# A change to a kernel

A Trainium2 kernel in raw Bass for eight cores. Each change is traced through the code before it is run; then its result is given, and at the end why.

## The inputs

From the reference program:

~~~python
kernel_name = 'mk_audio_tower_d1_tok_aud1d768_r4_ddd79c'
~~~

The reference program's inputs, by name, type and shape, before any split over the cores:

~~~text
x: float32 [8, 120000]
L0_tok_conv_w0: float32 [128, 1, 10]
L0_tok_ln_g0: float32 [128]
L0_tok_ln_b0: float32 [128]
L0_tok_conv_w1: float32 [128, 128, 3]
L0_tok_ln_g1: float32 [128]
L0_tok_ln_b1: float32 [128]
L0_tok_conv_w2: float32 [128, 128, 3]
L0_tok_ln_g2: float32 [128]
L0_tok_ln_b2: float32 [128]
L0_tok_conv_w3: float32 [128, 128, 3]
L0_tok_ln_g3: float32 [128]
L0_tok_ln_b3: float32 [128]
L0_tok_conv_w4: float32 [128, 128, 3]
L0_tok_ln_g4: float32 [128]
L0_tok_ln_b4: float32 [128]
L0_tok_conv_w5: float32 [128, 128, 2]
L0_tok_ln_g5: float32 [128]
L0_tok_ln_b5: float32 [128]
L0_tok_conv_w6: float32 [128, 128, 2]
L0_tok_ln_g6: float32 [128]
L0_tok_ln_b6: float32 [128]
L0_tok_fln_g: float32 [128]
L0_tok_fln_b: float32 [128]
L0_tok_proj_w: float32 [128, 192]
L0_tok_proj_b: float32 [192]
L0_attn_w_qkv: float32 [576, 192]
L0_attn_w_proj: float32 [192, 192]
L0_attn_b_proj: float32 [192]
L0_ffn_gate_weight: float32 [8, 192]
L0_ffn_gate_bias: float32 [8]
L0_ffn_w1: float32 [8, 128, 192]
L0_ffn_w2: float32 [8, 192, 128]
L0_ffn_w3: float32 [8, 128, 192]
L0_ffn_sw1: float32 [128, 192]
L0_ffn_sw2: float32 [192, 128]
L0_ffn_sw3: float32 [128, 192]
~~~

## The kernel

This version passes the check below. Parts that the changes do not touch are left out, as marked.

~~~python
import math
from contextlib import ExitStack
import numpy as np
import concourse.bass as bass
from concourse import mybir
f32 = mybir.dt.float32
f16 = mybir.dt.float16
bf16 = mybir.dt.bfloat16
i32 = mybir.dt.int32
ACT = mybir.ActivationFunctionType
ALU = mybir.AluOpType
AX = mybir.AxisListType
CH = 128
BATCH, POS_ALL = 8, 374
CORES = 8
POS = -(-POS_ALL // CORES)
POS_PAD = POS + 1
# ... lines 18 to 22 left out
STEPS = BATCH * POS_PAD * 64 // STEP0
# ... lines 24 to 27 left out
COLS = 512
XROWS = HALF * TAPS[0] * QUAD
SROWS = 3 * TAPS[0] * QUAD
X_LEN = STEP0 * (STEPS + 2) + 8
FRONT_SIZES = {"mask": XROWS, "chunk_sum": 8, "w0": CH, "w0_rows": QUAD * CH, "take_high": 1}
FRONT_COLS = sum(FRONT_SIZES.values())
FRONT_ENDS = np.cumsum(list(FRONT_SIZES.values())).tolist()
FRONT = {name: slice(end - size, end) for (name, size), end in zip(FRONT_SIZES.items(), FRONT_ENDS)}
# ... lines 36 to 40 left out
LAST = {G0: STEPS, G1: STEPS, G2: STEPS, G3: STEPS + 3}
UNITS = [("L0", 6), ("L0", 7), (G2, 0), (G2, 1), ("L0", 0), ("L0", 1), (G0, 0), ("L0", 2), (G0, 1), ("L0", 3),
         (G1, 0), ("L0", 4), (G1, 1), ("L0", 5), (G3, 0), (G3, 1)]
BEHIND = [1] * 4 + [0] * 12
UNIT = {kind: u for u, kind in enumerate(UNITS)}
BANK = [0, 1, 2, 0, 1, 2, 0, 1, 2, 0, 1, 2, 0, 1, 2, 1]
STAGE = [u % 4 for u in range(16)]
VECTOR_CASTS = [[], [UNIT[G2, 1]], [], [], [UNIT[G3, 0]]]
VECTOR_HIGH = [u for place in VECTOR_CASTS for u in place]
TILES = {G0: [(1, t) for t in range(8)], G1: [(1, t) for t in range(8, 16)],
# ... lines 51 to 57 stand in the diff
GRAM_OPS, GRAM_FROM = 7, 3
GRAM_LAST = STEPS - 2
GROUP_ROOT_AT = 480
G1_LINKS = 2 + GRAM_OPS
EARLY_OPS = 2
TAIL_STEPS = {3: (2, STEPS + 1), 4: (3, STEPS + 2), 5: (4, STEPS + 3)}
HALO_UNIT = [("L0", 7), (G1, 1), (G2, 1), (G3, 0), (G3, 1)]
def first_step(kind):
    return 0 if kind == "L0" else FIRST[kind]
def last_step(kind):
    return STEPS - 1 if kind == "L0" else LAST[kind]
# ... lines 69 to 79 left out
def half_order(s):
    return (1, 0) if s > STEPS else (0, 1)
# ... lines 82 to 85 left out
def step_count(g, s):
    return sum(x <= s for x, _ in halves(g))
# ... lines 88 to 90 left out
def halo_count(layer, n):
    return sum(halo_made(layer, x) for x in range(n + 1))
# ... lines 93 to 108 left out
def conv_tower(nc, d, keep):
    lasting, gain_s, WH, WL, H5, M, bias, ones, wt, loads, splits = keep
    ident, gains = lasting[:, 0:128], lasting[:, 128:144]
    ctx = ExitStack()
    with ctx:
        def sb(name, shape, dt=f32):
            return ctx.enter_context(nc.sbuf_tensor(name, shape, dt))
# ... lines 116 to 120 left out
        mask = front[0:XROWS, FRONT["mask"]]
# ... lines 122 to 140 left out
        S = sb("windows_stacked", [SROWS, HALF, COLS], f16)
# ... lines 142 to 153 left out
        A = [sb(f"gelu{k}", [128, COLS]) for k in range(4)]
# ... lines 155 to 235 left out
        def high_half(eng, u, n):
            s = n - BEHIND[u]
            eng.wait_ge(gelu_done, in_order(u, s))
# ... lines 239 to 241 left out
            if at >= FIRST[reader]:
                half = {G2: 0, G3: 1}.get(kind)
                eng.wait_ge(y_ready[reader], step_count(reader, at) if half is None else half_count(reader, at, half))
            for layer, last in enumerate(HALO_UNIT):
                if (kind, part) == last and halo_made(layer, s):
                    eng.wait_ge(halo[layer], halo_count(layer, s))
# ... lines 248 to 261 left out
        def wait_low(eng, u, s):
            n = in_order(u, s)
            if n > POOL_UNITS:
                eng.wait_ge(tail_low, n - POOL_UNITS)
            else:
                eng.wait_ge(low_done, n)
        def keep_halo(eng, layer, n, reader, count):
            if not halo_made(layer, n):
                return
            eng.wait_ge(y_ready[reader], count)
            wait_low(eng, UNIT[HALO_UNIT[layer]], n - 1)
# ... lines 273 to 275 left out
        def low_half(eng, u, n):
            s = n - BEHIND[u]
            eng.wait_ge(high_done[vector_high(u, s)], high_count(u, s))
            ops, done = (nc.vector, tail_low) if n > STEPS else (nc.gpsimd, low_done)
# ... lines 280 to 282 left out
            ins.then_inc(done, 1)
        @block.sync
        def _(sp):
# ... lines 286 to 322 left out
            for n in range(STEPS + 1):
                step(n)
                for dst, src, done in later[n * share:(n + 1) * share]:
                    sp.dma_start(dst, src).then_inc(done, 16)
# ... lines 327 to 331 left out
        def _(pe):
# ... lines 333 to 480 left out
            def turn_projection():
                pe.wait_ge(proj_c, 2)
                pe.wait_ge(xhl_done, GRAM_LAST + 2)
                pe.wait_ge(scaled[G2], step_count(G2, STEPS))
# ... lines 485 to 487 left out
                nc.tensor.transpose(join_turns[0:D2, 257:258], pbc[:, 128:D], ident[0:1, 0:1]).then_inc(proj_t, 1)
            def with_qkv(dst, w1, w2, cols):
                nc.tensor.matmul(dst, w1[:], wt["qkv1"][:, cols], start=True, stop=False)
                nc.tensor.matmul(dst, w2[:], wt["qkv2"][:, cols], start=False, stop=True).then_inc(qkv_made, 1)
# ... lines 492 to 531 left out
        def _(dve):
            done = [0]
            def chained(ins):
                done[0] += 1
                ins.then_inc(setup, 1)
                dve.wait_ge(setup, done[0])
# ... lines 538 to 549 left out
            nc.vector.tensor_tensor(gram[:], GB[0:XROWS, 0:XROWS], mask, ALU.mult).then_inc(w0_expanded, 1)
# ... lines 551 to 567 left out
            def gram_scale(g):
# ... lines 569 to 579 left out
                nc.vector.tensor_tensor(XHL[:, 1, :], scaled_windows, XHL[:, 0, :], ALU.subtract).then_inc(xhl_done, 1)
            every_square = stats[:].rearrange("p a (t x) -> p (a t) x", x=3)[:, :, 2]
            norm_links = {g: [0] for g in range(4)}
            def statistics(g, s, places, links, count):
                y = Y[YPAIR[g]]
                for p in sorted({n // 2 for n in places}):
                    if 2 * p + 1 in places:
                        pair = y[:, 2 * p:2 * p + 2, :].rearrange("p t c -> p c t")
                    else:
                        pair = y[:, 2 * p, :].unsqueeze(2).to_broadcast([128, CH, 2])
                    made = nc.vector.bn_stats(stats[:, p, :], pair)
                count[0] += 1
                made.then_inc(links, 1)
                dve.wait_ge(links, count[0])
            def scale(g, s, b):
# ... lines 595 to 627 left out
            def norm_half_ops(g, s, b, links, made):
                dve.wait_ge(y_ready[g], half_count(g, s, b))
                statistics(g, s, half_tiles(g, s, b), links, made)
                for op in rsqrt_ops(group_root[g], every_square[:, 4 * b:4 * b + 4], 4, 4 * b):
# ... lines 632 to 634 left out
                    dve.wait_ge(links, made[0])
# ... lines 636 to 653 left out
            nc.vector.tensor_tensor(WL[:, first, :], W[:, first, :], WH[:, first, :], ALU.subtract).then_inc(first_weights, 1)
# ... lines 655 to 679 left out
            def centre_projection():
# ... lines 681 to 688 left out
                out_bias, low = slice(3 * D, 5 * D), slice(32, BROWS)
                chained(nc.vector.tensor_copy(bias[:, out_bias], wt["out_bias"][:]))
                yield
                nc.vector.tensor_tensor(bias[low, out_bias], wt["out_bias"][low, :], bias[low, out_bias], ALU.subtract)
# ... lines 693 to 737 left out
        def _(act):
# ... lines 739 to 741 left out
            nc.scalar.activation(row_high[:], w0_rows, ACT.Copy).then_inc(row_link, 1)
            act.wait_ge(w_centred, 1)
            nc.scalar.activation(WH[:, TAPS[1]:, :], W[:, TAPS[1]:, :], ACT.Copy).then_inc(w_high, 1)
            act.wait_ge(lasting_in, 16)
            nc.scalar.activation(gain_s[:], gains[:, 0:8], ACT.Copy, scale=ROOT_CH).then_inc(gains_ready, 1)
            act.wait_ge(gains_ready, 1)
            act.wait_ge(act_zero, 2)
            def gelu(u, n):
# ... lines 750 to 754 left out
                for layer, _, c, cols in unit_target(u, s):
                    ins = nc.scalar.activation(A[STAGE[u]][:, c:c + cols], E[BANK[u]][:, c:c + cols], ACT.Gelu,
                                               scale=gain_s[:, layer:layer + 1], bias=gains[:, 8 + layer:9 + layer])
# ... lines 758 to 768 left out
            def split(n):
                act.wait_ge(raw_in, 16 * sum(len(srcs) for srcs, _, _ in splits))
                for k in SPLIT_STEPS.get(n, []):
                    nc.scalar.activation(splits[k][1][:], raw[k][:], ACT.Copy).then_inc(split_high, 1)
            def keep_projection():
                act.wait_ge(proj_t, 1)
                act.wait_ge(bias_cleared, 3)
                for dst, src in ((PT1[:], join_turns[:, 0:128]), (PT2[:], join_turns[0:D2, 128:256]),
                                 (PB1[:, 0:BROWS:32], join_turns[:, 256:257].to_broadcast([128, 2])),
                                 (PB2[:, 0:BROWS:32], join_turns[0:D2, 257:258].to_broadcast([D2, 2]))):
                    nc.scalar.activation(dst, src, ACT.Copy).then_inc(proj_k, 1)
            for n in range(STEPS + 1, STEPS + 4):
# ... lines 781 to 788 left out
                if n == STEPS + 1:
# ... lines 790 to 792 left out
                    nc.scalar.activation(bias[:, 0:D], join_bias_q, ACT.Copy).then_inc(bias_rounded, 1)
                    act.wait_ge(qkv_made, 3)
                    nc.scalar.activation(bias[:, D:3 * D], join_bias_kv, ACT.Copy).then_inc(bias_rounded, 1)
# ... lines 796 to 798 left out
        def _(pool):
# ... lines 800 to 825 left out
            nc.gpsimd.tensor_tensor(WL[:, rest, :], W[:, rest, :], WH[:, rest, :], ALU.subtract).then_inc(weights_ready, 1)
# ... lines 827 to 839 left out
            for n in range(STEPS + 1):
                step(n)
            for n in sorted(SPLIT_STEPS):
                for k in SPLIT_STEPS[n]:
# ... lines 844 to 846 left out
                    nc.gpsimd.tensor_tensor(lo[:], raw[k][0:p], hi[0:p], ALU.subtract)
D = 192
D2 = D - 128
GROUPS = 3
GPOS = POS_PAD // GROUPS
TOK = BATCH * GPOS
NTOK = GROUPS * TOK
BROWS = 33
HEADS, HD = 12, 16
SLOT = 32
CHUNK = 128 // SLOT
CHUNKS = HEADS // CHUNK
VSLOT = 4 * HD
VTILES = HEADS * VSLOT // 128
UNITS_VV = [(g, half, part) for g in range(GROUPS) for part in range(2) for half in range(2)]
VV_BANKS = [2, 3, 1]
TURN_BANKS = ((3, 1, 2), (0, 3, 1))
VT_VECTOR = ((0, 0), (0, 1), (1, 0), (1, 1))
VT_SCALAR = ((0, 2), (1, 2))
QS_AT, QD_AT, QX_AT = (2, 3), (3, 4), (4, 5)
QT_AT, QW_AT, QL_AT, MIX_AT, OVER_AT = 8, 9, 9, 11, 11
VV_FAR = 60000.0
FINAL_BANKS = (1, 2, 0)
KEPT = (4, 5)
MIX_BANKS = (6, 7, 0)
# ... lines 872 to 880 stand in the diff
EXPERT_ORDER = [EXPERTS] + list(range(EXPERTS))
# ... lines 882 to 889 stand in the diff
    ctx = ExitStack()
    with ctx:
        def sb(name, shape, dt=f32):
            return ctx.enter_context(nc.sbuf_tensor(name, shape, dt))
        B = [ctx.enter_context(nc.psum_tensor(f"bank{k}", [128, COLS], f32)) for k in range(8)]
        B16 = [b[:].bitcast(f16) for b in B]
        near_l = sb("same_position_left", [GPOS + 1, TOK], bf16)
        near_r = sb("same_position_right", [GPOS + 1, NTOK], bf16)
        TA = sb("normed_tokens", [TOK, GROUPS, 128])
        h6 = sb("h6", [128, NTOK])
        z = sb("z", [128, NTOK])
        h0 = sb("resid", [TOK, GROUPS, D])
        r2 = sb("attn_scale", [TOK, 4])
# ... lines 903 to 905 left out
        vhl = sb("values_high_low", [TOK, 2, GROUPS, HEADS, HD + 1], f16)
        vn = sb("values_normed", [TOK, GROUPS * HEADS, HD])
        VN = [sb(f"values_normed_halves{k}", [TOK, GROUPS, HEADS, VSLOT], f16) for k in range(2)]
        ident16 = sb("ident_f16", [128, 128], f16)
        Q = sb("queries", [GPOS, GROUPS, HEADS, SLOT])
        raw = sb("values_as_they_come", [TOK, GROUPS, D])
        v2 = sb("values_squared", [TOK, GROUPS, D])
        least = sb("least_squared_norm", [TOK, GROUPS])
        more, same = (sb(name, [TOK, GROUPS, EXPERTS, EXPERTS]) for name in ("ranks_above", "ranks_equal"))
        n2 = sb("value_norms", [TOK, GROUPS * HEADS])
        KT = [sb(f"keys_turned{c}", [128, NTOK]) for c in range(CHUNKS)]
        VT = [sb(f"values_turned{k}", [128, VTILES, NTOK], f16) for k in range(2)]
# ... lines 918 to 929 stand in the diff
        YS = sb("y_rest", [128, NTOK], f16)
        stats = sb("tstats", [TOK, 2, BN])
        rt = [sb(f"t_rsqrt{n}", [TOK, GROUPS * HEADS]) for n in range(3)]
        sc = sb("sc", [TOK, GROUPS, EXPERTS])
        biased = sb("biased", [TOK, GROUPS, EXPERTS])
        gs = sb("gs", [TOK, GROUPS, 4])
        gk = sb("gk", [TOK, GROUPS, 4])
        ek = sb("ek", [TOK, GROUPS, EXPERTS])
        em = sb("em", [TOK, GROUPS, EXPERTS])
        cw = sb("cw", [TOK, GROUPS, EXPERTS])
        wsum = sb("wsum", [TOK, GROUPS])
        sl = [sb(f"silu{k}", [128, NTOK]) for k in range(2)]
        U = [sb(f"hidden{k}", [128, NTOK]) for k in range(2)]
        UH = sb("hidden_high", [128, NFE, NTOK], f16)
# ... lines 944 to 954 stand in the diff
        def g_cols(g):
            return slice(g * TOK, (g + 1) * TOK)
        def query_weights_turned(g):
            return pair(P0_BANKS, g).rearrange("p (h q) -> p h q", h=HEADS)
        def turned_values(k, p):
            return B16[TURN_BANKS[k][p]][:, 0:2 * NTOK].rearrange("p (c t) -> p c t", c=2)
        def wait_hidden_low(eng, n):
            if n in VECTOR_UL:
                eng.wait_ge(S["hid_low_v"], VECTOR_UL.index(n) + 1)
            else:
                eng.wait_ge(S["hid_low"], n + 1)
        def pair(banks, g):
            return B[banks[g // 2]][:, g % 2 * D:g % 2 * D + D]
        @block.tensor
        def _(pe):
# ... lines 970 to 972 left out
            def turn(src, bank, width, sem_):
                for g in range(GROUPS):
                    last = nc.tensor.transpose(B[bank][0:width, g_cols(g)], src(g), ident[:])
                last.then_inc(sem_, 1)
            for g in range(GROUPS):
                k = 0
                for tap in range(TAPS[6]):
                    c = 257 + 2 * TOK * g + tap
                    for part, w in ((0, WH), (0, WL), (1, WH)):
                        last = nc.tensor.matmul(B[0][:, g_cols(g)], H5[:, part, c:c + 2 * TOK - 1:2], w[:, 14 + tap, :],
                                                start=(k == 0), stop=(k == 5))
                        k += 1
            last.then_inc(S["y6"], 1)
            keep_warm(FILL["layer 6 norm"])
            pe.wait_ge(S["t6"], 1)
            turn(lambda g: TA[:, g, :], 2, 128, S["e6"])
            keep_warm(FILL["layer 6 gelu"])
            pe.wait_ge(S["h6"], 1)
            for g in range(GROUPS):
                last = nc.tensor.transpose(B[3][:, g_cols(g)], h6[:, g_cols(g)], ident[:])
            last.then_inc(S["fl_in"], 1)
            keep_warm(FILL["last norm"])
            for g in range(GROUPS):
                pe.wait_ge(S["fl_t"], g + 1)
                nc.tensor.transpose(B[FINAL_BANKS[g]][:, 0:TOK], TA[:, g, :], ident[:]).then_inc(S["fl_e"], 1)
            for g in range(GROUPS):
# ... lines 999 to 1001 left out
                nc.tensor.matmul(o, ones[:], bias[:, 3 * D:4 * D], start=False, stop=True).then_inc(S["pj"], 1)
            for at, banks in ((D, (3, 2)), (0, (0, 1))):
                for g in range(GROUPS):
                    o = pair(banks, g)
                    nc.tensor.matmul(o, z[:, g_cols(g)], M[:, D + at:2 * D + at], start=True, stop=False)
                    nc.tensor.matmul(o, ones[:], bias[:, D + at:2 * D + at], start=False, stop=True).then_inc(S["qkv"], 1)
            for g in range(GROUPS):
                o = pair((6, 7), g)[0:GPOS, :]
                nc.tensor.matmul(o, z[:, g * TOK:g * TOK + GPOS], M[:, 0:D], start=True, stop=False)
                nc.tensor.matmul(o, ones[:, 0:GPOS], bias[:, 0:D], start=False, stop=True).then_inc(S["qkv"], 1)
# ... lines 1012 to 1015 left out
            pe.wait_ge(S["r2"], 1)
            again(0)
            again(1)
            pe.wait_ge(S["k_s"], GROUPS)
            pe.wait_ge(S["v_raw"], 2)
            for c in range(CHUNKS):
                turn(lambda g: K[:, g, CHUNK * c:CHUNK * (c + 1), :].rearrange("p h d -> p (h d)"), c, 128, S["kt"])
            pe.wait_ge(S["q_s"], GROUPS)
            for g in range(GROUPS):
                for c in range(CHUNKS):
                    n = g * CHUNKS + c
                    last = nc.tensor.transpose(B[7][:, n * GPOS:(n + 1) * GPOS],
                                               Q[:, g, CHUNK * c:CHUNK * (c + 1), :].rearrange("p h d -> p (h d)"),
                                               ident[0:GPOS, 0:GPOS])
            last.then_inc(S["qt"], 1)
            def query_scores(bank, chunks):
                rows = 64 * len(chunks)
                nc.tensor.matmul(B[bank][0:rows, 0:NTOK], near_l[:, 0:rows], near_r[:], start=True, stop=False)
                for c in chunks:
                    r = 64 * (c % 2)
                    for g in range(GROUPS):
                        last = nc.tensor.matmul(B[bank][r:r + 64, g_cols(g)],
                                                QB[:, g * CHUNKS + c, :, :].rearrange("p h q -> p (h q)"),
                                                KT[c][:, g_cols(g)], start=False, stop=(g == GROUPS - 1))
                last.then_inc(S["s0"], 1)
            again(2)
            pe.wait_ge(S["kt_s"], CHUNKS)
            for k in range(2):
                pe.wait_ge(S["mask"], k + 1)
                for made in ("vn", "vn_h") if k == 0 else ("vn_r",):
                    pe.wait_ge(S[made], 1)
                for p, bank in enumerate(TURN_BANKS[k]):
                    if k and p:
                        pe.wait_ge(S["vt_v"], p)
                    for c in range(2):
                        for g in range(GROUPS):
                            last = nc.tensor.transpose(B16[bank][:, c * NTOK + g * TOK:c * NTOK + (g + 1) * TOK],
                                                       VN[k][:, g, 4 * p + 2 * c:4 * p + 2 * c + 2, :].rearrange("p h d -> p (h d)"), ident16[:])
                    last.then_inc(S["vt"], 1)
            def vv_scores(n):
                g, half, third = UNITS_VV[n]
                bank = VV_BANKS[n % len(VV_BANKS)]
                rows = slice(VSLOT * half, VSLOT * (half + 1))
                if n < len(VV_BANKS):
# ... lines 1060 to 1066 stand in the diff
                                            start=True, stop=True)
                last.then_inc(S["vv"], 1)
            def query_weights_turn():
                pe.wait_ge(S["ex0"], 2)
                for g in range(GROUPS):
                    o = pair(P0_BANKS, g)
                    nc.tensor.transpose(o[:, 0:128], S0[:, 0, g_cols(g)], ident[:])
# ... lines 1074 to 1083 stand in the diff
                    nc.tensor.matmul(o, P[0][:, g, h, :], vhl[:, 0, g, h, :], start=True, stop=False)
                    nc.tensor.matmul(o, P[0][:, g, h, :], vhl[:, 1, g, h, :], start=False, stop=False)
                    last = nc.tensor.matmul(o, P[1][:, g, h, :], vhl[:, 0, g, h, :], start=False, stop=True)
                last.then_inc(S["av"], 1)
            for n in range(len(UNITS_VV)):
                vv_scores(n)
                for k, chunks in enumerate(((0, 1), (2,))):
                    if n == QS_AT[k]:
                        pe.wait_ge(S["qb"], CHUNK)
                        query_scores(6 + k, chunks)
                if n == QT_AT:
                    query_weights_turn()
                if n == MIX_AT:
                    mix(0)
# ... lines 1098 to 1110 stand in the diff
            mixed_turn(1)
            mixed_turn(GROUPS - 1)
            out_proj(0)
            out_proj(1)
            out_proj(GROUPS - 1)
            keep_warm(FILL["experts norm"])
            for g in range(GROUPS):
                pe.wait_ge(S["xn"], g + 1)
                for bank, width, cols in zip(NORMED_BANKS[g // 2], (128, D2), (slice(0, 128), slice(128, D))):
                    nc.tensor.transpose(B[bank][0:width, g_cols(g % 2)], xn[:, g, cols], ident).then_inc(S["yt"], 1)
            keep_warm(FILL["experts input"])
            pe.wait_ge(S["yl"], 4)
            for g in range(GROUPS):
                c = g_cols(g)
                o = B[6][:, g * EXPERTS:(g + 1) * EXPERTS]
                nc.tensor.matmul(o, YH[:, c], wt["gateah"][:], start=True, stop=False)
                nc.tensor.matmul(o, YH[:, c], wt["gateal"][:], start=False, stop=False)
                nc.tensor.matmul(o, YL[:, c], wt["gateah"][:], start=False, stop=False)
                nc.tensor.matmul(o, YS[:, c], wt["gatebh"][:], start=False, stop=False)
                last = nc.tensor.matmul(o, YS[0:D2, c], wt["gatebl"][:], start=False, stop=True)
            last.then_inc(S["gate"], 1)
            def hidden(n):
                e = EXPERT_ORDER[n]
                for bank, w, done, free in ((n % 2, "w1", "f1", "silu"), (2 + n % 2, "w3", "f3", "gated")):
                    if n >= 2:
                        pe.wait_ge(S[free], n - 1)
                    o = B[bank][:, 0:NTOK]
                    nc.tensor.matmul(o, wt[w + "ah"][:, e, :], YH[:], start=True, stop=False)
                    nc.tensor.matmul(o, wt[w + "ah"][:, e, :], YL[:], start=False, stop=False)
                    nc.tensor.matmul(o, wt[w + "al"][:, e, :], YH[:], start=False, stop=False)
                    nc.tensor.matmul(o, wt[w + "bh"][:, e, :], YS[:], start=False, stop=False)
                    nc.tensor.matmul(o, wt[w + "bl"][:, e, :], YS[0:D2, :], start=False, stop=True).then_inc(S[done], 1)
            def expert_out(n):
                e = EXPERT_ORDER[n]
                if n == 0:
                    pe.wait_ge(S["h0"], 2)
                elif n == 1:
                    pe.wait_ge(S["sig"], 1)
                elif n == NFE - 1:
                    pe.wait_ge(S["gated"], n)
                else:
                    pe.wait_ge(S["acc"], GROUPS * (n - 1))
                banks = out_banks(n)
                pe.wait_ge(S["hid_high"], n + 1)
# ... lines 1155 to 1159 left out
                for g in range(GROUPS):
                    nc.tensor.matmul(pair(banks, g), UL[:, n, g_cols(g)], wt["w2ah"][:, e, :],
                                     start=False, stop=(g != 0)).then_inc(S["fo"], 1)
# ... lines 1163 to 1170 left out
        def _(act):
            A = nc.scalar.activation
            act.wait_ge(S["e6"], 1)
            A(h6[:].rearrange("c (g b j) -> c b g j", g=GROUPS, b=BATCH),
              B[2][:, 0:NTOK].rearrange("c (b g j) -> c b g j", g=GROUPS, b=BATCH), ACT.Gelu, scale=gain_s[:, 6:7], bias=gains[:, 14:15]).then_inc(S["h6"], 1)
            for g in range(GROUPS):
                act.wait_ge(S["fl_e"], g + 1)
                A(z[:, g_cols(g)], B[FINAL_BANKS[g]][:, 0:TOK], ACT.Identity, scale=gain_s[:, 7:8], bias=gains[:, 15:16]).then_inc(S["z"], 1)
            act.wait_ge(S["tiny"], 1)
            A(tiny[:, 1:2], tiny[:, 0:1], ACT.Exp)
            for bank, some in ((3, slice(0, 2)), (2, slice(2, 3))):
                act.wait_ge(S["qkv"], some.stop)
                o = B[bank][:, 0:(some.stop - some.start) * D].rearrange("p (g c) -> p g c", c=D)
                A(v2[:, some, :], o, ACT.Square).then_inc(S["square"], 1)
                A(raw[:, some, :], o, ACT.Copy).then_inc(S["v_raw"], 1)
            act.wait_ge(S["r2"], 1)
            act.wait_ge(S["padded"], 3)
            for g in range(GROUPS):
                act.wait_ge(S["qkv"], GROUPS + max(g + 1, 2))
                A(K[:, g, :, 0:HD], pair((0, 1), g).rearrange("p (h d) -> p h d", h=HEADS), ACT.Copy,
                  scale=r2[:, g:g + 1]).then_inc(S["k_s"], 1)
            act.wait_ge(S["qkv"], 3 * GROUPS)
            for g in range(GROUPS):
                A(Q[:, g, :, 0:HD], pair((6, 7), g)[0:GPOS, :].rearrange("p (h d) -> p h d", h=HEADS), ACT.Copy,
                  scale=r2[0:GPOS, g:g + 1]).then_inc(S["q_s"], 1)
            act.wait_ge(S["kt"], 1)
            A(KT[0][:], B[0][:, 0:NTOK], ACT.Copy).then_inc(S["kt_s"], 1)
            act.wait_ge(S["vn_f"], 1)
            A(VN[0][:].rearrange("p g h d -> p (g h) d")[:, :, HD:2 * HD], vn[:], ACT.Copy).then_inc(S["vn_h"], 1)
            for c in range(1, CHUNKS):
                act.wait_ge(S["kt"], c + 1)
                A(KT[c][:], B[c][:, 0:NTOK], ACT.Copy).then_inc(S["kt_s"], 1)
            act.wait_ge(S["qt"], 1)
            for h in range(CHUNK):
                A(QB[:, :, h, :], B[7][:, 0:GROUPS * CHUNKS * GPOS].rearrange("p (n q) -> p n q", q=GPOS), ACT.Copy,
                  scale=wt["slots"][:, h:h + 1]).then_inc(S["qb"], 1)
            for k, p in VT_SCALAR:
                act.wait_ge(S["vt"], 3 * k + p + 1)
# ... lines 1209 to 1221 stand in the diff
                        A(S0[0:rows, k, :], S0[0:rows, k, :], ACT.Exp, scale=0.25).then_inc(S["ex0"], 1)
                if n == QW_AT:
                    for g in range(GROUPS):
                        act.wait_ge(S["p0t"], max(g + 1, 2))
                        A(P[0][:, g, :, 0:GPOS], query_weights_turned(g), ACT.Copy).then_inc(S["p0_high"], 1)
# ... lines 1227 to 1234 stand in the diff
                A(YH[:, cols], B[NORMED_BANKS[n][0]][:, wide], ACT.Copy).then_inc(S["yh"], 1)
                A(YS[0:D2, cols], B[NORMED_BANKS[n][1]][0:D2, wide], ACT.Copy).then_inc(S["yh"], 1)
            act.wait_ge(S["xn"], GROUPS)
            for n, some in enumerate((slice(0, 2), slice(2, 3))):
                A(h0[:, some, :], B[KEPT[n]][:, 0:(some.stop - some.start) * D].rearrange("p (g d) -> p g d", d=D), ACT.Copy).then_inc(S["h0"], 1)
            act.wait_ge(S["gate"], 1)
            A(sc[:], B[6][:, 0:GROUPS * EXPERTS].rearrange("p (g e) -> p g e", g=GROUPS), ACT.Sigmoid).then_inc(S["sig"], 1)
            for n in range(NFE):
                act.wait_ge(S["f1"], n + 1)
                if n >= 2:
                    act.wait_ge(S["gated"], n - 1)
                A(sl[n % 2][:], B[n % 2][:, 0:NTOK], ACT.Silu).then_inc(S["silu"], 1)
        @block.vector
        def _(dve):
# ... lines 1249 to 1254 left out
            def rsqrt(spare, source, n, low=None, eps=None, factor=1.0, dst=None, done=None):
# ... lines 1256 to 1269 left out
                chained(last) if done is None else last.then_inc(done, 1)
# ... lines 1271 to 1277 left out
            v.memset(tiny[:], 0.0).then_inc(S["tiny"], 1)
            dve.wait_ge(S["y6"], 1)
            token_stats(B[0][:, 0:256], B[0][:, 256:384], CH)
            r = rsqrt((0, NTOK), squares, 4, 0.0, EPS_SUM)
            v.tensor_tensor(TA[:], B[0][:, 0:NTOK].rearrange("p (g c) -> p g c", g=GROUPS),
                            r[:, 0:GROUPS].unsqueeze(2).to_broadcast([TOK, GROUPS, CH]), ALU.mult).then_inc(S["t6"], 1)
# ... lines 1284 to 1286 left out
            dve.wait_ge(S["fl_in"], 1)
            token_stats(B[3][:, 0:256], B[3][:, 256:384], CH)
            r = rsqrt((3, NTOK), squares, 4, 0.0, EPS_SUM)
            for g in range(GROUPS):
                v.tensor_scalar(TA[:, g, :], B[3][:, g_cols(g)], halves[:, g, 1:2], r[:, g:g + 1], ALU.subtract, ALU.mult)\
                    .then_inc(S["fl_t"], 1)
            dve.wait_ge(S["pj"], 2)
            v.bn_stats(stats[:, 0, :], B[KEPT[0]][:, 0:2 * D].rearrange("p (t c) -> p c t", t=2))
            dve.wait_ge(S["pj"], GROUPS)
            chained(v.bn_stats(stats[:, 1, :], B[KEPT[1]][:, 0:D].unsqueeze(2).to_broadcast([TOK, D, 2])))
            chained(v.tensor_scalar(least[:], squares[:, 0:GROUPS], D * 1e-5, 1e-12 / D, ALU.add, ALU.mult))
            rsqrt((KEPT[1], NTOK), squares, 4, 0.0, D * 1e-5, math.sqrt(D), r2[:], S["r2"])
            for n, some in enumerate((slice(0, 2), slice(2, 3))):
                dve.wait_ge(S["square"], n + 1)
                chained(v.reduce_sum(n2[:, some.start * HEADS:some.stop * HEADS], v2[:, some, :].rearrange("p g (h d) -> p (g h) d", h=HEADS), AX.X))
            n2g = n2[:].rearrange("p (g h) -> p g h", g=GROUPS)
            dve.wait_ge(S["v_raw"], 1)
            n2_max = B[3][:, NTOK:NTOK + GROUPS * HEADS]
            chained(v.tensor_tensor(n2_max.rearrange("p (g h) -> p g h", g=GROUPS), n2g,
                                    least[:].unsqueeze(2).to_broadcast([TOK, GROUPS, HEADS]), ALU.max))
            r = rsqrt((3, NTOK), n2_max, GROUPS * HEADS)
            dve.wait_ge(S["v_raw"], 2)
            v.tensor_tensor(vn[:], raw[:].rearrange("p g (h d) -> p (g h) d", h=HEADS),
                            r.unsqueeze(2).to_broadcast([TOK, GROUPS * HEADS, HD]), ALU.mult).then_inc(S["vn_f"], 1)
            dve.wait_ge(S["vn_f"], 1)
            first, second = (VN[k][:].rearrange("p g h d -> p (g h) d") for k in range(2))
            high, low = first[:, :, 0:HD], first[:, :, 2 * HD:3 * HD]
            chained(v.tensor_copy(high, vn[:]))
            v.tensor_tensor(low, vn[:], high, ALU.subtract).then_inc(S["vn"], 1)
            v.tensor_copy(second[:, :, 0:HD], high)
            v.tensor_copy(second[:, :, 2 * HD:3 * HD], high)
            dve.wait_ge(S["vn"], 1)
            v.tensor_copy(second[:, :, HD:2 * HD], low).then_inc(S["vn_r"], 1)
            for k, p in VT_VECTOR:
# ... lines 1321 to 1333 stand in the diff
            def query_softmax(k):
                rows = (128, 64)[k]
                dve.wait_ge(S["s0"], k + 1)
                scores = B[6 + k][0:rows, 0:NTOK].rearrange("p (g k) -> p g k", g=GROUPS)
                chained(v.reduce_max(m0[0:rows, k, :], scores, AX.X))
                v.tensor_tensor(S0[0:rows, k, :].rearrange("p (g k) -> p g k", g=GROUPS), scores,
                                m0[0:rows, k, :].unsqueeze(2).to_broadcast([rows, GROUPS, TOK]), ALU.subtract)\
                    .then_inc(S["s0in"], 1)
            def mixed_over_sum(g):
                dve.wait_ge(S["av"], g + 1)
# ... lines 1344 to 1346 left out
                                RZ[:, g, :].unsqueeze(2).to_broadcast([TOK, HEADS, HD]), ALU.mult).then_inc(S["o"], 1)
            for n in range(len(UNITS_VV)):
                split_unit(n)
                if n == OVER_AT:
                    mixed_over_sum(0)
                for k in range(2):
                    if n == QD_AT[k]:
                        query_softmax(k)
# ... lines 1355 to 1362 stand in the diff
                v.tensor_tensor(YL[:, cols], B[NORMED_BANKS[n][0]][:, wide], YH[:, cols], ALU.subtract).then_inc(S["yl"], 1)
                dve.wait_ge(S["yh"], 2 * n + 2)
                v.tensor_tensor(YS[D2:128, cols], B[NORMED_BANKS[n][1]][0:D2, wide], YS[0:D2, cols], ALU.subtract).then_inc(S["yl"], 1)
            dve.wait_ge(S["op"], 2)
            chained(v.bn_stats(stats[:, 0, :], B[KEPT[0]][:, 0:2 * D].rearrange("p (t c) -> p c t", t=2)))
            dve.wait_ge(S["op"], GROUPS)
            chained(v.bn_stats(stats[:, 1, :], B[KEPT[1]][:, 0:D].unsqueeze(2).to_broadcast([TOK, D, 2])))
            r = rsqrt((KEPT[1], NTOK), squares, 4, 0.0, D * 1e-5, math.sqrt(D))
            for g in range(GROUPS):
                v.tensor_scalar(xn[:, g, :], pair(KEPT, g), halves[:, g, 1:2], r[:, g:g + 1], ALU.subtract, ALU.mult).then_inc(S["xn"], 1)
            normed_low(0, slice(0, 2))
            normed_low(1, slice(2, 3))
            def gated(n):
                dve.wait_ge(S["silu"], n + 1)
                dve.wait_ge(S["f3"], n + 1)
                if n >= 2:
                    wait_hidden_low(dve, n - 2)
                v.tensor_tensor(U[n % 2][:], sl[n % 2][:], B[2 + n % 2][:, 0:NTOK], ALU.mult).then_inc(S["gated"], 1)
                dve.wait_ge(S["gated"], n + 1)
                v.tensor_copy(UH[:, n, :], U[n % 2][:]).then_inc(S["hid_high"], 1)
                if n in VECTOR_UL:
                    dve.wait_ge(S["hid_high"], n + 1)
                    v.tensor_tensor(UL[:, n, :], U[n % 2][:], UH[:, n, :], ALU.subtract).then_inc(S["hid_low_v"], 1)
            def add_expert(n):
                e = EXPERT_ORDER[n]
                for g in range(GROUPS):
                    dve.wait_ge(S["fo"], GROUPS * n + max(g + 1, 2))
                    if n:
                        dve.wait_ge(S["acc"], GROUPS * (n - 1) + g + 1)
                        ins = v.scalar_tensor_tensor(h0[:, g, :], pair(out_banks(n), g), cw[:, g, e:e + 1], h0[:, g, :],
                                                     ALU.mult, ALU.add)
                    else:
                        ins = v.tensor_tensor(h0[:, g, :], pair(out_banks(0), g), h0[:, g, :], ALU.add)
                    ins.then_inc(S["acc"], 1)
# ... lines 1397 to 1406 left out
            dve.wait_ge(S["sig"], 1)
            chained(v.tensor_tensor(biased[:], sc[:], wt["gate_b"][:].unsqueeze(1).to_broadcast([TOK, GROUPS, EXPERTS]), ALU.add))
# ... lines 1409 to 1417 left out
            before(em[:], ek[:], EXPERTS, order, (more, same))
            gated(1)
# ... lines 1420 to 1424 left out
            chained(v.tensor_tensor(cw[:], cw[:], wsum[:].unsqueeze(2).to_broadcast([TOK, GROUPS, EXPERTS]), ALU.mult))
            dve.wait_ge(S["h0"], 2)
            for n in range(2, NFE):
                gated(n)
                add_expert(n - 2)
            add_expert(NFE - 2)
            add_expert(NFE - 1)
        @block.gpsimd
        def _(pool):
            nc.gpsimd.memset(K[:], 0.0).then_inc(S["padded"], 1)
            nc.gpsimd.memset(V[:], 1.0).then_inc(S["padded"], 1)
            nc.gpsimd.memset(Q[:], 0.0).then_inc(S["padded"], 1)
            pool.wait_ge(S["tiny"], 1)
            for k in range(2):
                nc.gpsimd.tensor_tensor(VN[k][:].rearrange("p g h d -> p (g h) d")[:, :, 3 * HD:],
                                        wt["near_v"][:, k * GPOS:(k + 1) * GPOS].unsqueeze(1).to_broadcast([TOK, GROUPS * HEADS, GPOS]),
                                        no_bias[:].unsqueeze(1).to_broadcast([TOK, GROUPS * HEADS, GPOS]), ALU.add).then_inc(S["mask"], 1)
            flat = V[:].rearrange("p g h d -> p (g h d)")
            halves_v = vhl[:].rearrange("p k g h d -> p k (g h d)")
            pool.wait_ge(S["v_raw"], 2)
            pool.wait_ge(S["r2"], 1)
            pool.wait_ge(S["padded"], 2)
            nc.gpsimd.tensor_tensor(V[:, :, :, 0:HD], raw[:].rearrange("p g (h d) -> p g h d", h=HEADS),
                                    r2[:, 0:GROUPS].unsqueeze(2).unsqueeze(3).to_broadcast([TOK, GROUPS, HEADS, HD]), ALU.mult)\
                .then_inc(S["v_s"], 1)
            pool.wait_ge(S["v_s"], 1)
            nc.gpsimd.tensor_tensor(halves_v[:, 0, :], flat, no_bias[:].to_broadcast([TOK, GROUPS * HEADS * (HD + 1)]), ALU.add)\
# ... lines 1452 to 1461 stand in the diff
                pool.wait_ge(S["hid_high"], n + 1)
                nc.gpsimd.tensor_tensor(UL[:, n, :], U[n % 2][:], UH[:, n, :], ALU.subtract).then_inc(S["hid_low"], 1)
        @block.sync
        def _(sp):
            for n, gs_ in enumerate((slice(0, 2), slice(2, 3))):
                sp.wait_ge(S["acc"], GROUPS * (NFE - 1) + gs_.stop)
                sp.dma_start(out[gs_].rearrange("g p d -> p g d"), h0[:, gs_, :]).then_inc(out_left, 16)
            sp.wait_ge(out_left, 32)
# ... lines 1470 to 1479 stand in the diff
        def sb(name, shape, dt=f32):
            return ctx.enter_context(nc.sbuf_tensor(name, shape, dt))
        S = {n: ctx.enter_context(nc.semaphore("s_" + n)) for n in TOKEN_SIGNALS}
        link = ctx.enter_context(nc.semaphore("token_link"))
        out_left = ctx.enter_context(nc.semaphore("out_left"))
        lasting = sb("ident_and_gains", [128, 144])
        gain_s = sb("gain_scaled", [128, 8])
        WH = sb("conv_w_high", [128, 16, CH], f16)
        WL = sb("conv_w_low", [128, 16, CH], f16)
        M = sb("proj_qkv", [128, 3 * D])
        bias = sb("bias_rows", [BROWS, 5 * D], f16)
        ones = sb("ones", [BROWS, TOK], f16)
        H5 = sb("act5", [128, 2, (STEPS + 3) * 128], f16)
# ... lines 1493 to 1499 stand in the diff
        loads = [(wt[n][:], src[n]) for n in WEIGHTS]
        splits = []
        for n, shape in SPLIT.items():
            for part, rows in (("a", 128), ("b", D2))[:1 if n == "w2" else 2]:
                hi = sb(f"w_{n}{part}_high", [128, *shape], f16)
                lo = sb(f"w_{n}{part}_low", [rows, *shape], f16)
                wt[f"{n}{part}h"], wt[f"{n}{part}l"] = hi, lo
                srcs = [(0, d[n][0:128])] if part == "a" else [(0, d[n][128:D]), (D2, d[n][128:D])]
                splits.append((srcs, hi, lo))
        keep = (lasting, gain_s, WH, WL, H5, M, bias, ones)
        conv_tower(nc, d, (*keep, wt, loads, splits))
        tokens_part(nc, keep, wt, out, S, link, out_left)
def layout(inputs):
# ... lines 1513 to 1530 left out
    front[:XROWS, FRONT["mask"]] = chunk[:, None] == chunk[None, :]
# ... lines 1532 to 1537 left out
    out_bias = np.zeros((BROWS, 2 * D), np.float32)
    out_bias[[0, BROWS - 1]] = np.concatenate([f(t + "proj_b"), f("L0_attn_b_proj")])
    n = "L0_ffn_"
    both = lambda a, b, axes: np.concatenate([f(n + a), f(n + b)[None]], axis=0).transpose(axes)
# ... lines 1542 to 1549 left out
    earlier = np.tril(np.ones((EXPERTS, EXPERTS), np.float32), -1).reshape(1, -1)
    made = {
# ... lines 1552 to 1560 left out
    made = {k: np.ascontiguousarray(a) for k, a in made.items()}
# ... lines 1562 to 1576 left out
~~~

## The check

Each version is built for the chip and then run in the instruction-level simulator with its race detector on. The run must end, and the outputs must be finite and agree with the reference within bounds. A version can fail by a data race, a semaphore race, a deadlock, NaN or inf, wrong values, a read of memory that it has not written, or a refusal by the build. The simulator fills memory that was never written with NaN and refuses most reads of bytes that still belong to an earlier tile.

## Change 1, to the kernel above

~~~diff
--- before.py
+++ after.py
@@ -51,7 +51,7 @@
          G2: [(2, t) for t in range(8)],
          G3: [(3, t) for t in range(4)] + [(4, 0), (4, 1), (5, 0)]}
 YPAIR = {G0: 0, G1: 1, G3: 0, G2: 1}
-SPLIT_STEPS = {STEPS + 1: [0, 1, 2, 3, 4], STEPS + 2: [5, 6]}
+SPLIT_STEPS = {STEPS + 1: [0, 1, 2, 3, 4, 5, 6], STEPS + 2: [7, 8]}
 JOIN_STEP = STEPS
 FILL = {"layer 3 gelu": 8, "layer 4 norm": 6, "layer 4 gelu": 6, "layer 5 norm": 6, "layer 5 gelu": 6,
         "layer 6 norm": 10, "layer 6 gelu": 2, "last norm": 12, "experts norm": 8, "experts input": 4}
@@ -872,9 +872,7 @@
 P0_BANKS = (0, 7)
 MIXED_BANKS = (2, 3, 1)
 NORMED_BANKS = ((0, 1), (2, 3))
-PF = 6
-POOL_LOW = (0, 1, 3, 4, 6, 7, 9)
-SCALAR_HIGH = (2, 6, 10)
+VV_VECTOR = (5, 9)
 FAR = float(2.0 ** 100)
 EXPERTS, INTER = 8, 128
 NFE = EXPERTS + 1
@@ -882,8 +880,8 @@
 def out_banks(n):
     return (1, 3) if n == NFE - 1 else ((4, 5), (6, 7))[n % 2]
 VECTOR_UL = (NFE - 2, NFE - 1)
-TOKEN_SIGNALS = ("tiny y6 t6 e6 h6 fl_in fl_t fl_e z pj h0 r2 padded qkv v_s k_s q_s mask vn_f vn vn_h vn_r v_split p_high p_high_a p_low_v p_low_p kt kt_s qt qb vt vt_s vv ex "
-                 "s0 s0in ex0 p0t p0_high p0_low av o ot ot_s op xn yt yh yl gate sig f1 f3 silu gated hid_high hid_low hid_low_v fo acc square v_raw vt_v").split()
+TOKEN_SIGNALS = ("tiny y6 t6 e6 h6 fl_in fl_t fl_e z pj h0 r2 padded qkv v_s k_s q_s mask vn_f vn vn_h vn_r v_split p_high p_high_a p_low kt kt_s qt qb vt vt_s vv ex "
+                 "s0 s0in ex0 p0t p0_high p0_low av o ot ot_s ot_l op xn yt yh yl gate sig f1 f3 silu gated hid_high hid_low hid_low_v fo acc square v_raw vt_v").split()
 def tokens_part(nc, keep, wt, out, S, link, out_left):
     lasting, gain_s, WH, WL, H5, M, bias, ones = keep
     ident, gains = lasting[:, 0:128], lasting[:, 128:144]
@@ -918,12 +916,12 @@
         QB = sb("queries_by_head", [128, GROUPS * CHUNKS, CHUNK, GPOS])
         m0 = sb("query_max", [128, 2, GROUPS])
         S0 = sb("query_scores", [128, 2, NTOK])
-        Pf = [sb(f"weights_turned{k}", [TOK, CHUNKS, TOK])[:, :, GPOS:] for k in range(PF)]
         P = [sb(f"weights_turned_{name}", [TOK, GROUPS, HEADS, TOK], f16) for name in ("high", "low")]
         RZ = sb("one_over_sum", [TOK, GROUPS, HEADS])
         O = sb("mixed", [TOK, GROUPS, D])
-        XT1 = sb("mixed_turned1", [128, NTOK])
-        XT2 = sb("mixed_turned2", [D2, NTOK])
+        XH = sb("mixed_turned_high", [128, NTOK], f16)
+        XL = sb("mixed_turned_low", [128, NTOK], f16)
+        XS = sb("mixed_turned_rest", [128, NTOK], f16)
         xn = sb("xn", [TOK, GROUPS, D])
         YH = sb("y_high", [128, NTOK], f16)
         YL = sb("y_low", [128, NTOK], f16)
@@ -944,11 +942,10 @@
         UL = sb("hidden_low", [128, NFE, NTOK], f16)
         tiny = sb("table_probe", [1, 2])
         block = ctx.enter_context(nc.Block())
-        def low_count(n):
-            return sum((u in POOL_LOW) == (n in POOL_LOW) for u in range(n + 1))
-        def wait_high(eng, n):
-            eng.wait_ge(S["ex"], n + 1)
-            eng.wait_ge(S["p_high_a" if n in SCALAR_HIGH else "p_high"], sum((u in SCALAR_HIGH) == (n in SCALAR_HIGH) for u in range(n + 1)))
+        def high_weights_count(n):
+            return sum((u in VV_VECTOR) == (n in VV_VECTOR) for u in range(n + 1))
+        def unit_scores(n):
+            return B[VV_BANKS[n % len(VV_BANKS)]][:, 0:NTOK].rearrange("p (c q) -> p c q", c=CHUNKS)[:, :, GPOS:]
         def unit_weights(part, n):
             g, half, third = UNITS_VV[n]
             return P[part][:, g, 6 * third + half:6 * third + 6:2, GPOS:]
@@ -1060,7 +1057,7 @@
                     pe.wait_ge(S["vt_v"], 4)
                     pe.wait_ge(S["vt_s"], 2 if n == 2 else 1)
                 else:
-                    pe.wait_ge(S["ex"], n - len(VV_BANKS) + 1)
+                    pe.wait_ge(S["p_low"], n - len(VV_BANKS) + 1)
                 for k in range(3):
                     c = 3 * third + k
                     last = nc.tensor.matmul(B[bank][:, k * TOK:(k + 1) * TOK], VT[0][rows, c, g_cols(g)], VT[1][rows, c, g_cols(g)],
@@ -1074,10 +1071,7 @@
                     nc.tensor.transpose(o[:, 128:D], S0[0:64, 1, g_cols(g)], ident[0:64, 0:64]).then_inc(S["p0t"], 1)
             def mix(g):
                 pe.wait_ge(S["v_split"], 2)
-                for done, made in (("p_high", False), ("p_high_a", True)):
-                    pe.wait_ge(S[done], sum((u in SCALAR_HIGH) == made for u in range(CHUNK * (g + 1))))
-                pe.wait_ge(S["p_low_v"], sum(u not in POOL_LOW for u in range(CHUNK * (g + 1))))
-                pe.wait_ge(S["p_low_p"], sum(u in POOL_LOW for u in range(CHUNK * (g + 1))))
+                pe.wait_ge(S["p_low"], CHUNK * (g + 1))
                 pe.wait_ge(S["p0_low"], GROUPS if g else 1)
                 for h in range(HEADS):
                     o = B[MIX_BANKS[g]][:, h * (HD + 1):(h + 1) * (HD + 1)]
@@ -1098,13 +1092,19 @@
             def mixed_turn(g):
                 pe.wait_ge(S["o"], g + 1)
                 if g == GROUPS - 1:
-                    pe.wait_ge(S["ex"], len(UNITS_VV))
+                    pe.wait_ge(S["p_low"], len(UNITS_VV))
                 nc.tensor.transpose(B[MIXED_BANKS[g]][:, 0:TOK], O[:, g, 0:128], ident).then_inc(S["ot"], 1)
                 nc.tensor.transpose(B[MIXED_BANKS[g]][0:D2, TOK:2 * TOK], O[:, g, 128:D], ident).then_inc(S["ot"], 1)
             def out_proj(g):
+                c = g_cols(g)
+                o = pair(KEPT, g)
                 pe.wait_ge(S["ot_s"], 2 * (g + 1))
-                nc.tensor.matmul(pair(KEPT, g), XT1[:, g_cols(g)], wt["op1"][:], start=False, stop=False)
-                nc.tensor.matmul(pair(KEPT, g), XT2[:, g_cols(g)], wt["op2"][:], start=False, stop=(g != 0)).then_inc(S["op"], 1)
+                nc.tensor.matmul(o, XH[:, c], wt["woah"][:], start=False, stop=False)
+                nc.tensor.matmul(o, XH[:, c], wt["woal"][:], start=False, stop=False)
+                nc.tensor.matmul(o, XS[0:D2, c], wt["wobl"][:], start=False, stop=False)
+                pe.wait_ge(S["ot_l"], 2 * (g + 1))
+                nc.tensor.matmul(o, XL[:, c], wt["woah"][:], start=False, stop=False)
+                nc.tensor.matmul(o, XS[:, c], wt["wobh"][:], start=False, stop=(g != 0)).then_inc(S["op"], 1)
             mix(1)
             mix(GROUPS - 1)
             mixed_turn(0)
@@ -1209,13 +1209,9 @@
                 A(VT[k][:, 2 * p:2 * p + 2, :], turned_values(k, p), ACT.Copy).then_inc(S["vt_s"], 1)
             for n in range(len(UNITS_VV)):
                 act.wait_ge(S["vv"], n + 1)
-                if n >= len(Pf):
-                    m = n - len(Pf)
-                    act.wait_ge(S["p_low_p" if m in POOL_LOW else "p_low_v"], low_count(m))
-                scores = B[VV_BANKS[n % len(VV_BANKS)]][:, 0:NTOK].rearrange("p (c q) -> p c q", c=CHUNKS)[:, :, GPOS:]
-                if n in SCALAR_HIGH:
-                    A(unit_weights(0, n), scores, ACT.Exp, scale=0.25).then_inc(S["p_high_a"], 1)
-                A(Pf[n % len(Pf)], scores, ACT.Exp, scale=0.25).then_inc(S["ex"], 1)
+                if n not in VV_VECTOR:
+                    A(unit_weights(0, n), unit_scores(n), ACT.Exp, scale=0.25).then_inc(S["p_high_a"], 1)
+                A(unit_scores(n), unit_scores(n), ACT.Exp, scale=0.25).then_inc(S["ex"], 1)
                 for k, rows in enumerate((128, 64)):
                     if n == QX_AT[k]:
                         act.wait_ge(S["s0in"], k + 1)
@@ -1227,8 +1223,8 @@
             A(tiny[:, 1:2], tiny[:, 0:1], ACT.Sigmoid)
             for g in range(GROUPS):
                 act.wait_ge(S["ot"], 2 * (g + 1))
-                A(XT1[:, g_cols(g)], B[MIXED_BANKS[g]][:, 0:TOK], ACT.Copy).then_inc(S["ot_s"], 1)
-                A(XT2[:, g_cols(g)], B[MIXED_BANKS[g]][0:D2, TOK:2 * TOK], ACT.Copy).then_inc(S["ot_s"], 1)
+                A(XH[:, g_cols(g)], B[MIXED_BANKS[g]][:, 0:TOK], ACT.Copy).then_inc(S["ot_s"], 1)
+                A(XS[0:D2, g_cols(g)], B[MIXED_BANKS[g]][0:D2, TOK:2 * TOK], ACT.Copy).then_inc(S["ot_s"], 1)
             for n, some in enumerate((slice(0, 2), slice(2, 3))):
                 cols, wide = slice(some.start * TOK, some.stop * TOK), slice(0, (some.stop - some.start) * TOK)
                 act.wait_ge(S["yt"], 2 * some.stop)
@@ -1321,13 +1317,11 @@
                 dve.wait_ge(S["vt"], 3 * k + p + 1)
                 v.tensor_copy(VT[k][:, 2 * p:2 * p + 2, :], turned_values(k, p)).then_inc(S["vt_v"], 1)
             def split_unit(n):
-                if n not in SCALAR_HIGH:
-                    dve.wait_ge(S["ex"], n + 1)
-                    v.tensor_copy(unit_weights(0, n), Pf[n % len(Pf)]).then_inc(S["p_high"], 1)
-                if n not in POOL_LOW:
-                    wait_high(dve, n)
-                    v.tensor_tensor(unit_weights(1, n), Pf[n % len(Pf)], unit_weights(0, n), ALU.subtract)\
-                        .then_inc(S["p_low_v"], 1)
+                dve.wait_ge(S["ex"], n + 1)
+                if n in VV_VECTOR:
+                    v.tensor_copy(unit_weights(0, n), unit_scores(n)).then_inc(S["p_high"], 1)
+                dve.wait_ge(S["p_high" if n in VV_VECTOR else "p_high_a"], high_weights_count(n))
+                v.tensor_tensor(unit_weights(1, n), unit_scores(n), unit_weights(0, n), ALU.subtract).then_inc(S["p_low"], 1)
             def query_weights_low(g):
                 dve.wait_ge(S["p0_high"], max(g + 1, 2))
                 v.tensor_tensor(P[1][:, g, :, 0:GPOS], query_weights_turned(g), P[0][:, g, :, 0:GPOS], ALU.subtract).then_inc(S["p0_low"], 1)
@@ -1355,8 +1349,14 @@
                 if n == QL_AT:
                     for g in range(GROUPS):
                         query_weights_low(g)
+            def mixed_low(g):
+                dve.wait_ge(S["ot_s"], 2 * (g + 1))
+                v.tensor_tensor(XL[:, g_cols(g)], B[MIXED_BANKS[g]][:, 0:TOK], XH[:, g_cols(g)], ALU.subtract).then_inc(S["ot_l"], 1)
+                v.tensor_tensor(XS[D2:128, g_cols(g)], B[MIXED_BANKS[g]][0:D2, TOK:2 * TOK], XS[0:D2, g_cols(g)], ALU.subtract).then_inc(S["ot_l"], 1)
             mixed_over_sum(1)
             mixed_over_sum(GROUPS - 1)
+            for g in range(GROUPS):
+                mixed_low(g)
             def normed_low(n, some):
                 cols, wide = slice(some.start * TOK, some.stop * TOK), slice(0, (some.stop - some.start) * TOK)
                 dve.wait_ge(S["yh"], 2 * n + 1)
@@ -1452,10 +1452,6 @@
                 .then_inc(S["v_split"], 1)
             pool.wait_ge(S["v_split"], 1)
             nc.gpsimd.tensor_tensor(halves_v[:, 1, :], flat, halves_v[:, 0, :], ALU.subtract).then_inc(S["v_split"], 1)
-            for n in POOL_LOW:
-                wait_high(pool, n)
-                nc.gpsimd.tensor_tensor(unit_weights(1, n), Pf[n % len(Pf)], unit_weights(0, n), ALU.subtract)\
-                    .then_inc(S["p_low_p"], 1)
             for n in range(NFE):
                 if n in VECTOR_UL:
                     continue
@@ -1470,10 +1466,10 @@
 JOIN_LOADS = 5
 WEIGHTS = {
     "proj": [128, D], "proj_b": [1, D], "qkv1": [128, 3 * D], "qkv2": [D2, 3 * D],
-    "out_bias": [BROWS, 2 * D], "op1": [128, D], "op2": [D2, D], "gate_b": [TOK, EXPERTS],
+    "out_bias": [BROWS, 2 * D], "gate_b": [TOK, EXPERTS],
     "earlier": [TOK, EXPERTS * EXPERTS], "slots": [128, CHUNK], "near_l": [GPOS + 1, TOK], "near_r": [GPOS + 1, NTOK], "near_v": [TOK, 2 * GPOS],
 }
-SPLIT = {"gate": [EXPERTS], "w1": [NFE, INTER], "w3": [NFE, INTER], "w2": [NFE, D]}
+SPLIT = {"gate": [EXPERTS], "wo": [D], "w1": [NFE, INTER], "w3": [NFE, INTER], "w2": [NFE, D]}
 def audio_tower(nc, d, out):
     ctx = ExitStack()
     with ctx:
@@ -1493,7 +1489,7 @@
         wt = {n: sb("w_" + n, shape, f32) for n, shape in WEIGHTS.items()}
         src = {
             "proj": d["proj"], "proj_b": d["proj_b"], "qkv1": d["wqkv"][0:128, :], "qkv2": d["wqkv"][128:D, :],
-            "op1": d["wo"][0:128, :], "op2": d["wo"][128:D, :], "out_bias": d["out_bias"],
+            "out_bias": d["out_bias"],
             "gate_b": d["gate_b"], "earlier": d["earlier"],
             "slots": d["slots"], "near_l": d["near_l"], "near_r": d["near_r"], "near_v": d["near_v"],
         }
~~~

### Trace

1. The diff in order:
   - `SPLIT_STEPS`: split indices 0 to 8 instead of 0 to 6.
   - Constants: `PF`, `POOL_LOW` and `SCALAR_HIGH` go, `VV_VECTOR = (5, 9)` comes.
   - Semaphores: `p_low_v` and `p_low_p` go, `p_low` and `ot_l` come.
   - Buffers: `Pf`, `XT1` and `XT2` go; `XH`, `XL` and `XS` (f16) come.
   - Helpers `high_weights_count` and `unit_scores` (banks 2, 3, 1).
   - PE: `vv_scores`, `mix` and `mixed_turn` wait on `p_low`; `out_proj` uses five f16 matmuls.
   - ACT: Exp to f16 weights, then Exp in place in PSUM; copies to `XH` and `XS`.
   - DVE: new `split_unit`, new `mixed_low`.
   - Pool: the low-weights loop goes.
   - Weights: `op1` and `op2` go, `wo` joins `SPLIT`.

2. Do the split indices match the list? `SPLIT` is gate, wo, w1, w3, w2. Each gives parts a and b, except w2 with a alone: 2+2+2+2+1 = 9 entries, 0 to 8. The schedule names 0 to 6 and 7, 8. The old list had seven entries, also all named. `wt[f"{n}{part}h"]` gives `woah`, `woal`, `wobh`, `wobl`, exactly the names used. ACT waits for `16 * sum(len(srcs)...)`, which is computed. The declarations of `raw` and the DMA slices are left out; the printed formulas follow the list.

3. Who fills `wobh` rows 64 to 127? `srcs` for part b is `[(0, d[n][128:D]), (D2, d[n][128:D])]`, so both halves hold the same rows of `wo`. `wobl` is [64, 192]. With `XS[0:64]` high and `XS[64:128]` low, the product `XS`·`wobh` is (high+low)·weight-high. Adding `XH`·`woah`, `XH`·`woal`, `XL`·`woah` and `XS[0:64]`·`wobl` drops only low·low. The contraction rows match: 128, 128, 64, 128, 128. The values are right to a small rounding.

4. Do the loads keep their meaning? The five entries before `gate_b` are proj, proj_b, qkv1, qkv2 and out_bias, and `JOIN_LOADS = 5` still takes these. `src` drops the same two keys as `WEIGHTS`.

5. Sizes: `GPOS` = 48/3 = 16, `TOK` = 128, `NTOK` = 384. `unit_scores` is [128, 3, 112]. `unit_weights` takes heads 6·third+half in steps of 2, three heads, also [128, 3, 112].
   Space in the token part: minus at least 6·3·128·4 = 9216 bytes, minus 3072, plus 2304. Lasting weights: minus 1536, plus 4·384 = 1536. The total shrinks there.

6. Unit 0. PE makes `vv` 1 in bank 2. ACT reads the bank into `P[0]` and increments `p_high_a` to 1, then runs Exp in place and increments `ex` to 1. Does the in-place write spoil the first read? Both are ACTIVATEs on ScalarE, whose queue is strict FIFO according to the Trainium skill (PSUM page). The second reads the same raw scores with the same pattern and writes each element only after reading it, behind the first's read. No result of the first is read by the second. The output is fp32, legal for ScalarE in PSUM.

7. DVE `split_unit(0)` waits for `ex` 1 and `p_high_a` 1, and subtracts with one PSUM and one SBUF input into f16 SBUF; `p_low` becomes 1. Only one tensor input lies in PSUM, as required.
   Unit 5: ACT skips the high write. DVE waits for `ex` 6, copies, increments `p_high` to 1, waits for 1, then subtracts, so the same-engine read-after-write is guarded.
   Unit 9: `p_high` 2. Unit 10: the non-vector units up to 10 number 9, and ACT has incremented `p_high_a` exactly 9 times. Unit 11: 10.

8. Bank reuse. `vv_scores(3)` writes bank 2 after `p_low` ≥ 1, when the DVE read of unit 0 has ended; DVE had waited for `ex` 1, so ACT's in-place write has ended too. `vv_scores(8)` waits for 6, `vv_scores(11)` for 9. Can DVE and ACT meet in a bank? ACT returns to bank 2 for unit 3 only after `vv` 4, which lies behind `p_low` 1; DVE touches a unit only after its `ex`. No collision remains. The first three units keep the `vt_v` and `vt_s` waits.

9. Can the tighter ring deadlock?
   - DVE after unit 3 waits for `s0` 1, issued by PE after unit 2; PE needs `qb`, which ACT made before the loop.
   - After unit 4, DVE waits for `s0` 2, which PE issues after unit 3; unit 3 needs only `p_low` 1.
   - ACT after unit 4 waits for `s0in` 1, given after `split_unit(3)`; after unit 5 it waits for `s0in` 2, given after `split_unit(4)`, whose `ex` 5 is out.
   - PE after unit 8 waits for `ex0` 2, made by ACT at unit 5.
   - ACT at unit 9 waits for `p0t`, issued after unit 8; DVE at 9 then gets `p0_high`.
   - PE `vv_scores(11)` needs `p_low` 9, from unit 8. `mix(0)` needs `p_low` 4 and `p0_low` 1, from DVE at 9.
   - DVE at 11 waits for `av` 1 from that `mix(0)`.
   Every wait points to work that can already proceed.

10. `mix(g)` waits for `p_low` 4(g+1), and `UNITS_VV` places four units per group. The high halves from ACT are covered through DVE's wait on `p_high_a`, and DVE's own copies through its wait on `p_high`. The query columns stay behind `p0_low`. Bank 6, 7 or 0 is written after the earlier readers: banks 7 and 0 follow `p0_low` 3.

11. Does `mixed_turn(0)` overwrite unit 9's bank 2 too early? It has no `p_low` wait of its own, but `mix(GROUPS - 1)` stands before it on PE and waits for `p_low` 12.

12. `out_proj(0)`: ACT gives `ot_s` 2 after `XH` and `XS[0:64]`. DVE waits for `ot_s` 2 before reading the same bank, so these readers of one bank are ordered. DVE writes `XL` and `XS[64:128]`, `ot_l` 2. PE reads `XS[0:64]` before the `ot_l` wait, and the full `XS` after it; DVE's write covers other partitions. Group 2 uses 6 and 6. `mixed_low` stands after all `mixed_over_sum`, whose `av` counts come before PE waits for `ot_l`, so there is no cycle. The subtraction's SBUF input starts at 0 and its output at 64, a full-quadrant boundary.

13. Later reuse: `xn` transposes into banks 0 to 3 come after PE waited for `ot_l` 6. Removing the Pool loop takes away only its `wait_high` waits; the later Pool work waits for `hid_high` itself. Stopping conditions on banks 4 and 5 are unchanged: `start=False`, last `stop=(g != 0)`.

14. No fault is found. The riskiest new access is the in-place Exp in banks 2, 3 and 1 beside DVE's reads; `dve.wait_ge(S["ex"], n + 1)` and PE's wait on `S["p_low"]` close it. The left-out staging code for nine splits leaves a small doubt. The forecast is a pass.

Verdict before the run: it passes the check (chance of passing: 85 in 100).

### Result

The version passed the check. It also gave the right result on a Trainium2 chip.

## Why change 1 passed

A near version failed with a data race:

~~~text
PsumBankConflict: PSUM bank conflict (core 0): DVE READ(bank2) and the earlier Activation READ(bank2) both use PSUM bank 2, partitions 0-31, and nothing orders them: the earlier instruction is Activation instruction #262 and engine DVE is only synchronized with Activation instructions through #261.
Prior Instruction I-5144 : ACT Activation out=[dt.float16@mixed_turned_rest_set:[[384, 64], [1, 128]]] in=[dt.float32@bank2_set+128:[[512, 64], [1, 128]], 0, 1, 0] func=ActivationFunctionType.Copy  update:S[s_ot_s]++1
[cut]
~~~

From that version to this one:

~~~diff
--- before.py
+++ after.py
@@ -1351,7 +1351,6 @@
                         query_weights_low(g)
             def mixed_low(g):
-                dve.wait_ge(S["ot_s"], 2 * g + 1)
+                dve.wait_ge(S["ot_s"], 2 * (g + 1))
                 v.tensor_tensor(XL[:, g_cols(g)], B[MIXED_BANKS[g]][:, 0:TOK], XH[:, g_cols(g)], ALU.subtract).then_inc(S["ot_l"], 1)
-                dve.wait_ge(S["ot_s"], 2 * g + 2)
                 v.tensor_tensor(XS[D2:128, g_cols(g)], B[MIXED_BANKS[g]][0:D2, TOK:2 * TOK], XS[0:D2, g_cols(g)], ALU.subtract).then_inc(S["ot_l"], 1)
             mixed_over_sum(1)
~~~

The easiest place to break is `mixed_low`, where ScalarE and VectorE both read the same PSUM bank. For group 0, PE puts both transposes into bank 2, since `MIXED_BANKS = (2, 3, 1)`. ScalarE then makes two copies from it, into `XH` and into `XS[0:D2]`, each adding one to `ot_s`.

VectorE subtracts from the same bank only after `dve.wait_ge(S["ot_s"], 2 * (g + 1))`: counts 2, 4 and 6, both copies finished. The near version waited for `2 * g + 1` before the `XL` subtraction. At count 1 the data of `XH` is complete, but the copy to `XS` may still be reading. The message names that copy, into `mixed_turned_rest_set` from `bank2_set+128`, as the unordered earlier read. The part of the message that is shown does not print the VectorE instruction. The diff leaves only the `XL` subtraction of group 0: it reads bank 2 after a wait for count 1, the `XH` copy, while the subtraction into `XS` waited for count 2.

The rule is in the message and in the Trainium skill's PSUM page: two engines on one bank and quadrant must be ordered, even when both only read and the columns differ.

The other new risk, Exp in place in banks 2, 3 and 1, is held by VectorE's wait on `ex` before each read, and by PE's wait for `p_low` at `n - len(VV_BANKS) + 1` before the bank is refilled. Each unit's low half is subtracted last, so that count covers every reader.

The trace in hindsight. The forecast was right. Step 12 decided it: it waited for `ot_s` 2 before the shared bank and called the readers of one bank ordered, which is the very line that the near version lacked. Steps 8 and 9 closed the tighter bank ring with correct counts: 1, 6 and 9 of `p_low` for units 3, 8 and 11. The pass settles for this build the doubt of steps 2 and 14 about the nine splits, whose staging code is left out, and the use of `JOIN_LOADS` in step 4, also on left-out lines. The chip run gave the right result as well.

To carry over. When a change lets VectorE read a PSUM bank that ScalarE also reads, check that VectorE waits for the last ScalarE instruction before it on that bank and quadrant, not only for the one that makes its operand, and that later ScalarE instructions there wait for VectorE.
